# A change to a kernel

A Trainium2 kernel in raw Bass. Each change is traced through the code before it is run; then its result is given, and at the end why.

## The inputs

From the reference program:

~~~python
kernel_name = 'mk_adj_resnorm_d4_adj_r2_2f38fe'
~~~

The reference program's inputs, by name, type and shape:

~~~text
x: float32 [4096, 128]
adj: float32 [4096, 4096]
L0_gnn_W_msg: float32 [128, 128]
L0_gnn_b_msg: float32 [128]
L0_gnn_W_ih: float32 [384, 128]
L0_gnn_W_hh: float32 [384, 128]
L0_gnn_b_ih: float32 [384]
L0_gnn_b_hh: float32 [384]
L1_gnn_weight: float32 [128, 128]
L1_gnn_bias: float32 [128]
L2_gnn_Wq: float32 [128, 128]
L2_gnn_bq: float32 [128]
L2_gnn_Wk: float32 [128, 128]
L2_gnn_bk: float32 [128]
L2_gnn_Wv: float32 [128, 128]
L2_gnn_bv: float32 [128]
L2_gnn_Ws: float32 [128, 128]
L2_gnn_bs: float32 [128]
L2_gnn_Wb: float32 [384, 1]
L3_gnn_weight: float32 [128, 128]
L3_gnn_bias: float32 [128]
~~~

## The kernel

This version passes the check below. Parts that the changes do not touch are left out, as marked.

~~~python
from contextlib import ExitStack
import concourse.bass as bass
from concourse import mybir
F32 = mybir.dt.float32
F32R = mybir.dt.float32r
BF16 = mybir.dt.bfloat16
ALU = mybir.AluOpType
ACT = mybir.ActivationFunctionType
AX = mybir.AxisListType
P = 128
N = 4096
CONSTS = 6
WEIGHTS = 19
TILES = N // P
CHUNK = 512
CHUNKS = N // CHUNK
TPC = CHUNK // P
SLOTS = 8
JPS = TILES // SLOTS
H, C = 4, 32
BLOCK = 1024
BLOCKS = N // BLOCK
COLS = TPC * BLOCKS
UPB = BLOCK // P
SCORE_SCALE = 1.0 / float(C) ** 0.5
MASKED = -1.0e30
LOWEST = -1.0e20
LN_EPS = 1e-5
# ... lines 29 to 43 stand in the diff
    i = n * H + u // 2 + lead
    if i < COLS * H:
        return c, i // H, i % H
    return None if last_chunk else (c + 1, i // H - COLS, i % H)
class Steps:
    def __init__(self, *names):
        self.names = names
    def __call__(self, c, name):
        return c * len(self.names) + self.names.index(name) + 1
# ... lines 53 to 67 left out
    def bank(self, use):
        return self.BANKS[self.uses.index(use) % len(self.BANKS)]
# ... lines 70 to 81 left out
TURN_BANKS = TurnBanks()
# ... lines 83 to 85 left out
def build_program(nc, adj_cols, adj, x_tiles, x_t, w_msg, b_msg, w_ih, w_hh, b_ih, b_hh, w_gcn, b_gcn,
# ... lines 87 to 93 left out
    with ExitStack() as ctx:
        def sb(name, shape, dt=F32):
            return ctx.enter_context(nc.sbuf_tensor(name, shape, dt))
        def sem(name):
            return ctx.enter_context(nc.semaphore(name))
        k4 = sb("k4", [P, H, N], F32R)
        parts = sb("parts", [P, 2, CHUNK], F32R)
        stat_x = sb("stat_x", [P, TILES, P])
        stat_s = sb("stat_s", [P, TILES, P])
        arena = sb("arena", [P, 25600])
        ident = sb("ident", [P, P])
        wgcn = sb("wgcn", [P, P])
        wq = sb("wq", [P, P])
        wk = sb("wk", [P, P])
        wvs = sb("wvs", [P, 2 * P])
        whyp = sb("whyp", [P, P])
        bgcn = sb("bgcn", [P, P])
        bvs = sb("bvs", [P, 2 * P])
        wbo = sb("wbo", [P, P])
        wbr = sb("wbr", [P, P])
        hbias = sb("hbias", [P, P])
        small = sb("small", [P, 340])
        taken = [0]
# ... lines 117 to 122 left out
        minus_half, half, minus_one = cut(4), cut(4), cut(4)
        dinv = cut(TILES)
        deg = cut(4)
        deg_on = cut(4)
        bn6 = cut(24)
        mean_var = cut(8).rearrange("p (t k) -> p t k", k=2)
        rstd = cut(4)
# ... lines 130 to 132 left out
        blocksum = cut(32).rearrange("p (b k) -> p b k", b=2)
        rowmax, rowsum, noedge, rrow = cut(4), cut(4), cut(4), cut(4)
        mix = cut(16)
        mix2 = cut(16)
        zz, ez, beta = cut(4), cut(4), cut(4)
        xx, mm, mh, hh = cut(4), cut(4), cut(4), cut(4)
        s1, s2, s3, s4, s5, s6, s7 = [cut(4) for _ in range(7)]
        t1, t2, t3 = [cut(4) for _ in range(3)]
        RING = SLOTS * JPS * CHUNK
# ... lines 142 to 144 left out
        colsum = arena[:, RING + 10 * CHUNK:RING + 12 * CHUNK]
# ... lines 146 to 150 left out
        cols = arena[:, 0:4 * H * BLOCK].rearrange("p (s h n) -> p s h n", s=4, h=H)
        at = 4 * H * BLOCK
        turned = arena[:, at:at + 4 * CHUNK].rearrange("p (s n) -> p s n", s=4)
        at += 4 * CHUNK
        adj_in = arena[:, at:at + 2 * BLOCK].rearrange("p (s n) -> p s n", s=2)
        at += 2 * BLOCK
        maskbias = arena[:, at:at + BLOCK].bitcast(BF16).rearrange("p (s n) -> p s n", s=2)
        at += BLOCK
        o_t, wide, o_n, root_g, x2_g, y_g, x3_g, mx_g = [arena[:, at + i * CHUNK:at + (i + 1) * CHUNK]
                                                        for i in range(8)]
        x3_t = wide
        bank = ctx.enter_context(nc.psum_tensor("bank", [P, 8, CHUNK], F32))
        def tiles(ap):
            return ap.rearrange("p (t f) -> p t f", f=P)
        def per_tile(row, n=TPC):
            return row.unsqueeze(1).to_broadcast([P, n, P])
        x_in = sem("x_in")
# ... lines 168 to 176 left out
        gru_pe, gru_act, gru_dve, gru_pool = [sem(f"gru_{e}") for e in ("pe", "act", "dve", "pool")]
        gru_xt_in, gru_x1_out = sem("gru_xt_in"), sem("gru_x1_out")
        GP = Steps("degree", "msg", "r", "z", "n_in", "n_hid", "y_turned", "x1_turned", "support")
        GA = Steps("agg", "msg", "r", "z", "n", "x1_t")
        GV = Steps("degree", "deg_on", "hn", "rhn", "npre", "diff", "zdiff", "nz", "y", "bn6", "bn", "x1", "dinv", "scaled")
# ... lines 182 to 190 left out
        q4_landed = [sem(f"q4_landed{s}") for s in range(2)]
        bias_ready = sem("bias_ready")
        scores_ready = sem("scores_ready")
        masked_ready = sem("masked_ready")
        shift_ready = sem("shift_ready")
        exp_ready = sem("exp_ready")
        unit_turned = sem("unit_turned")
# ... lines 198 to 217 stand in the diff
        HA = Steps("agg", "uu", "tanh", "ln_a", "ln_b", "w", "ww", "tanh2")
        HV = Steps("y", "bn6", "bn", "out")
        HG = Steps("un", "un_max", "p", "un_inv", "fac", "wn", "wn_max", "p2", "wn_inv", "f2", "fh", "eps", "rstd")
        block = ctx.enter_context(nc.Block())
        @block.sync
        def _(sp):
# ... lines 224 to 247 left out
            def load_queries(c, t, fresh):
                if not (fresh and t < 2):
                    sp.wait_ge(scores_ready, (c * TPC + t - 1) * BLOCKS * H)
                for g in range(4):
                    sp.dma_start(parts[g * C:(g + 1) * C, t % 2, :].bitcast(F32).rearrange("p (h n) -> p h n", h=H),
                                 q4_dram[bass.ds(c, 1), g, :, :, t * P:(t + 1) * P].rearrange("o h c n -> (o c) h n")
                                 ).then_inc(q4_landed[t % 2], 16)
            def attention_loads(c, first):
                for m in range(COLS):
# ... lines 257 to 269 stand in the diff
            def store_x3(c):
                sp.wait_ge(att_dve, AV(c, "x3"))
                sp.dma_start(x3_dram[:, bass.ds(c * CHUNK, CHUNK)], x3_g).then_inc(att_x3_out, 16)
            sp.wait_ge(ring_multiplied, 2 * CHUNKS * SLOTS)
            sp.wait_ge(gcn_dve, CV(CHUNKS - 1, "root"))
            sp.wait_ge(gcn_q_out, 64 * CHUNKS)
            sp.wait_ge(gcn_k4_in, 64 * CHUNKS)
            sp.wait_ge(gcn_root_out, 16 * CHUNKS)
            sp.wait_ge(gcn_x2_out, 16 * CHUNKS)
            attention_loads(0, True)
            load_residuals(0)
            for m in range(COLS):
                if m % BLOCKS == 0:
                    load_queries(1, m // BLOCKS, False)
                load_mask(1, m, False)
                if m == 11:
                    store_x3(0)
            with sp.Fori(2, CHUNKS) as c:
                attention_loads(c, False)
            load_residuals(CHUNKS - 1)
            sp.wait_ge(unit_turned, CHUNKS * COLS * UPB)
# ... lines 291 to 294 left out
            sp.wait_ge(hyp_out, 16 * CHUNKS)
        @block.tensor
        def _(pe):
# ... lines 298 to 301 left out
            def product(layer, c, hooks):
                stat = stat_x if layer == 0 else stat_s
                for s in range(SLOTS):
# ... lines 305 to 310 left out
                    for hook in hooks.get(s, ()):
                        hook()
            def degree(c):
                pe.wait_ge(ring_summed, (c + 1) * SLOTS)
                for t in range(TPC):
                    for half_ in range(2):
                        last = pe.matmul(bank[:, 1, t:t + 1], colsum[:, half_ * CHUNK + t * P:half_ * CHUNK + (t + 1) * P],
                                         ones, start=(half_ == 0), stop=(half_ == 1))
                last.then_inc(gru_pe, 1)
            def message(c):
                pe.wait_ge(gru_act, GA(c, "agg"))
                pe.matmul(bank[:, 2, :], wmsg, agg_t, start=True, stop=True).then_inc(gru_pe, 1)
            def gates(c):
                pe.wait_ge(gru_act, GA(c, "msg"))
                pe.wait_ge(gru_xt_in, 16 * (c + 1))
                for g in range(2):
                    pe.matmul(bank[:, 3 + g, :], wih[:, g * P:(g + 1) * P], msg_t, start=True, stop=False)
                    pe.matmul(bank[:, 3 + g, :], whh[:, g * P:(g + 1) * P], xt_in, start=False,
                              stop=True).then_inc(gru_pe, 1)
                pe.matmul(bank[:, 5, :], wih[:, 2 * P:3 * P], msg_t, start=True, stop=True).then_inc(gru_pe, 1)
                pe.matmul(bank[:, 6, :], whh[:, 2 * P:3 * P], xt_in, start=True, stop=True).then_inc(gru_pe, 1)
            def turn_y(c):
                pe.wait_ge(gru_dve, GV(c, "y"))
                turn4(7, y_t).then_inc(gru_pe, 1)
            def turn_x1(c):
                pe.wait_ge(gru_dve, GV(c, "x1"))
                turn4(7, x_new).then_inc(gru_pe, 1)
            def support(c):
                pe.wait_ge(gru_act, GA(c, "x1_t"))
                pe.wait_ge(gru_dve, GV(c, "degree"))
                for t in range(TPC):
# ... lines 342 to 350 stand in the diff
            def turn_x2(c):
                pe.wait_ge(gcn_dve, CV(c, "x2"))
                turn4(1, x_new).then_inc(gcn_pe, 1)
            def project(c):
                pe.wait_ge(gcn_act, CA(c, "x2_t"))
                pe.matmul(bank[:, 3, :], wk[:, :], x_new_t, start=True, stop=True).then_inc(gcn_pe, 1)
                pe.matmul(bank[:, 4, :], wq[:, :], x_new_t, start=True, stop=True).then_inc(gcn_pe, 1)
                for t in range(TPC):
                    last = pe.matmul(bank[:, 5 + t // 2, (t % 2) * 256:(t % 2) * 256 + 256],
# ... lines 360 to 366 stand in the diff
                        hook()
            pe.wait_ge(x_in, 16)
# ... lines 369 to 371 left out
            with pe.Fori(1, CHUNKS) as c:
                pe.wait_ge(gru_act, GA(c - 1, "agg"))
# ... lines 374 to 380 stand in the diff
                pe.wait_ge(gcn_act, CA(c - 1, "agg"))
                product(1, c, gcn_hooks(c - 1))
# ... lines 383 to 406 left out
                    pe.wait_ge(tile_dve, TV((c - chunks) * TPC + prev[1] // BLOCKS - 1, "wide"))
                else:
                    pe.wait_ge(att_act, AA(c - chunks - 1, {"x3": "x3_t", "mx": "mx"}[prev[0]]))
            def turn_unit(c, n, u, first):
# ... lines 411 to 413 left out
                b_ = TURN_BANKS.bank(("unit", n, u))
# ... lines 415 to 449 left out
            def attention(c, first, last_chunk):
                for n in range(COLS):
                    for u in range(UPB):
                        ahead = head_ahead(c, n, u, SCORE_LEAD, last_chunk)
# ... lines 454 to 477 left out
            attention(CHUNKS - 1, False, True)
            def turn_u(c):
# ... lines 480 to 491 stand in the diff
            turn_u(last)
        @block.scalar
        def _(act):
# ... lines 495 to 578 left out
            def block_weights(c, t):
                g = c * TPC + t
                act.wait_ge(tile_dve, TV(g, "below"))
                act.activation(mix, mix, ACT.Exp, scale=SCORE_SCALE).then_inc(tile_act, 1)
# ... lines 583 to 588 left out
            def post_steps(c, x3_bank, mx_bank, wide_free):
                def beta_exp():
                    act.wait_ge(att_dve, AV(c, "zz"))
                    act.activation(ez, zz, ACT.Exp, scale=-1.0).then_inc(att_act, 1)
                def copy_x3():
                    act.wait_ge(att_pe, AP_(c, "x3_turned"))
                    act.wait_ge(tile_dve, TV(wide_free, "out"))
                    act.activation(x3_t, bank[:, x3_bank, :], ACT.Copy).then_inc(att_act, 1)
                def copy_mx():
                    act.wait_ge(att_pe, AP_(c, "mx"))
                    act.activation(mx_g, bank[:, mx_bank, :], ACT.Copy).then_inc(att_act, 1)
                def logs(name):
                    act.wait_ge(att_pool, AG(c, name))
                    act.activation(t1, s3, ACT.Ln, bias=1.0, scale=1.0).then_inc(att_act, 1)
                    act.activation(t2, s3, ACT.Ln, bias=1.0, scale=-1.0).then_inc(att_act, 1)
# ... lines 604 to 620 stand in the diff
                            elif not first:
                                copy_out(c - 1, TPC - 1)
                        if u not in VECTOR_UNITS:
                            copy_unit(c, n, u, first)
                        ahead = head_ahead(c, n, u, EXP_LEAD, last_chunk)
# ... lines 626 to 629 left out
            for i in range(EXP_LEAD):
                exponent(0, i // H, i % H)
            attention(0, True, False)
# ... lines 633 to 644 stand in the diff
                else:
                    act.wait_ge(hyp_dve, HV(c - 1, "y"))
                act.dma_start(res_in, x3_dram[:, bass.ds(c * CHUNK, CHUNK)]).then_inc(hyp_in, 16)
                act.wait_ge(ring_multiplied, (2 * CHUNKS + c + 1) * SLOTS)
# ... lines 649 to 660 left out
                for t in range(TPC):
                    last = act.activation(msg_t[:, t * P:(t + 1) * P], bank[:, 1, t * P:(t + 1) * P], ACT.Relu,
                                          scale=s5[:, t:t + 1])
# ... lines 664 to 670 left out
                act.activation(t1, s7, ACT.Tanh).then_inc(hyp_act, 1)
                act.wait_ge(hyp_dve, HV(c, "out"))
                act.dma_start(out[:, bass.ds(c * CHUNK, CHUNK)], x_new).then_inc(hyp_out, 16)
            hyperbolic(0, True)
            with act.Fori(1, CHUNKS) as c:
                hyperbolic(c, False)
        @block.vector
        def _(dve):
            def norm_stats(src, sem_, st, c):
                for t in range(TPC):
                    last = dve.bn_stats(bn6[:, 6 * t:6 * t + 6], src[:, t * P:(t + 1) * P])
                last.then_inc(sem_, 1)
                dve.wait_ge(sem_, st(c, "bn6"))
                dve.nop(nofuse=True)
                for t in range(TPC):
                    last = dve.bn_aggr(mean_var[:, t, :], bn6[:, 6 * t:6 * t + 6])
                last.then_inc(sem_, 1)
            def normalise(dst, src):
                for t in range(TPC):
                    last = dve.tensor_scalar(dst[:, t * P:(t + 1) * P], src[:, t * P:(t + 1) * P],
                                             mean_var[:, t, 0:1], rstd[:, t:t + 1], ALU.subtract, ALU.mult)
                return last
            dve.wait_ge(weights_in, 16 * WEIGHTS)
            dve.tensor_tensor(wbo[:, :], wbo[:, :], wb3, ALU.add).then_inc(bias_dve, 1)
            dve.tensor_tensor(wbr[:, :], wbr[:, :], wb3, ALU.subtract).then_inc(bias_dve, 1)
            dve.tensor_tensor(brz, bih[:, 0:2], bhh[:, 0:2], ALU.add).then_inc(bias_dve, 1)
# ... lines 697 to 703 left out
            def sum_slot(c, s, fresh):
# ... lines 705 to 707 left out
                if s == 0:
                    if not fresh:
                        dve.wait_ge(gru_pe, GP(c - 1, "degree"))
                    dve.tensor_tensor(colsum, lo, hi, ALU.add).then_inc(ring_summed, 1)
                else:
                    dve.wait_ge(ring_summed, c * SLOTS + s)
                    dve.tensor_tensor(colsum, colsum, lo, ALU.add).then_inc(half_summed, 1)
                    dve.wait_ge(half_summed, c * (SLOTS - 1) + s)
                    dve.tensor_tensor(colsum, colsum, hi, ALU.add).then_inc(ring_summed, 1)
            def gru_steps(c):
                def degree():
                    dve.wait_ge(gru_pe, GP(c, "degree"))
                    dve.tensor_scalar(deg, bank[:, 1, 0:4], 1.0, None, ALU.add).then_inc(gru_dve, 1)
                    dve.wait_ge(gru_dve, GV(c, "degree"))
                    dve.tensor_scalar(deg_on, deg, 0.0, None, ALU.is_gt).then_inc(gru_dve, 1)
                def gate():
                    dve.wait_ge(gru_pe, GP(c, "n_hid"))
                    dve.tensor_scalar(hn_t, bank[:, 6, :], bhh[:, 2:3], 0.5, ALU.add, ALU.mult).then_inc(gru_dve, 1)
                    dve.wait_ge(gru_dve, GV(c, "hn"))
                    dve.wait_ge(gru_act, GA(c, "r"))
                    dve.scalar_tensor_tensor(hn_t, r_t, 1.0, hn_t, ALU.add, ALU.mult).then_inc(gru_dve, 1)
                    dve.wait_ge(gru_dve, GV(c, "rhn"))
                    dve.tensor_tensor(hn_t, bank[:, 5, :], hn_t, ALU.add).then_inc(gru_dve, 1)
                def blend():
                    dve.wait_ge(gru_act, GA(c, "n"))
                    dve.tensor_tensor(y_t, xt_in, n_t, ALU.subtract).then_inc(gru_dve, 1)
                    dve.wait_ge(gru_dve, GV(c, "diff"))
                    dve.scalar_tensor_tensor(y_t, z_t, 1.0, y_t, ALU.add, ALU.mult).then_inc(gru_dve, 1)
                    dve.wait_ge(gru_dve, GV(c, "zdiff"))
                    dve.scalar_tensor_tensor(y_t, y_t, 0.5, n_t, ALU.mult, ALU.add).then_inc(gru_dve, 1)
                    dve.wait_ge(gru_dve, GV(c, "nz"))
                    dve.tensor_tensor(y_t, y_t, xt_in, ALU.add).then_inc(gru_dve, 1)
                def stats():
                    dve.wait_ge(gru_pe, GP(c, "y_turned"))
                    norm_stats(bank[:, 7, :], gru_dve, GV, c)
                def norm():
                    dve.wait_ge(gru_pool, GG(c, "rstd"))
                    normalise(x_new, bank[:, 7, :]).then_inc(gru_dve, 1)
                def scale():
                    dve.wait_ge(gru_pool, GG(c, "deg_pow"))
                    dcol = dinv[:, bass.ds(c * TPC, TPC)]
                    dve.tensor_tensor(dcol, deg, deg_on, ALU.mult).then_inc(gru_dve, 1)
                    dve.wait_ge(gru_dve, GV(c, "dinv"))
# ... lines 751 to 757 stand in the diff
                    for step in steps.get(s, ()):
# ... lines 759 to 766 left out
            def gcn(c):
# ... lines 768 to 773 left out
                for t in range(TPC):
                    s_ = slice(t * P, (t + 1) * P)
# ... lines 776 to 800 left out
            def mask(c, m, h, first):
                t, b = m // BLOCKS, m % BLOCKS
                if h == 0:
                    dve.wait_ge(bias_ready, c * COLS + m + 1)
                    if not (first and m < 4):
                        dve.wait_ge(unit_turned, (c * COLS + m - 3) * UPB)
                dve.wait_ge(scores_ready, (c * COLS + m) * H + h + 1)
                dve.nop(nofuse=True)
                i = b * H + h
                dve.tensor_tensor_reduce(out=cols[:, m % 4, h, :],
                                         in0=bank[:, 2 * (h % 2):2 * (h % 2) + 2, :].rearrange("p b n -> p (b n)"),
                                         in1=maskbias[:, m % 2, :], scale=1.0, scalar=LOWEST, op0=ALU.add,
                                         op1=ALU.max, accum_out=blockmax[:, t % 2, i:i + 1]).then_inc(masked_ready, 1)
                if h == H - 1:
                    dve.wait_ge(masked_ready, (c * COLS + m) * H + H)
                    dve.tensor_scalar(shift[:, t % 2, b * H:(b + 1) * H], blockmax[:, t % 2, b * H:(b + 1) * H],
                                      -SCORE_SCALE, None, ALU.mult).then_inc(shift_ready, 1)
            def copy_unit(c, n, u, first):
                k = n * UPB + u
                dve.wait_ge(unit_turned, c * COLS * UPB + k + 1)
                if not (first and k < 4):
                    dve.wait_ge(unit_used, c * COLS * UPB + k - 3)
                dve.tensor_copy(turned[:, k % 4, :], bank[:, TURN_BANKS.bank(("unit", n, u)), :]).then_inc(unit_copied_dve, 1)
            def below_max(c, t):
                g = c * TPC + t
                bm = blockmax[:, t % 2, :].rearrange("p (b h) -> p b h", h=H)
                dve.wait_ge(masked_ready, (g + 1) * BLOCKS * H)
                dve.tensor_reduce(rowmax, bm.rearrange("p b h -> p h b"), AX.X, ALU.max).then_inc(tile_dve, 1)
# ... lines 829 to 875 stand in the diff
                    normalise(x3_g, y_g).then_inc(att_dve, 1)
                def norm_x3():
                    dve.wait_ge(att_pool, AG(c, "x3sq"))
                    dve.tensor_reduce(xx, tiles(y_g), AX.X, ALU.add).then_inc(att_dve, 1)
# ... lines 880 to 908 stand in the diff
                    for u in range(UPB):
                        ahead = head_ahead(c, n, u, MASK_LEAD, last_chunk)
                        if u % 2 == 0 and ahead:
# ... lines 912 to 927 stand in the diff
                mask(0, i // H, i % H, True)
            attention(0, True, False)
# ... lines 930 to 940 stand in the diff
                dve.wait_ge(hyp_dve, HV(c, "y"))
                norm_stats(y_n, hyp_dve, HV, c)
                dve.wait_ge(hyp_pool, HG(c, "rstd"))
# ... lines 944 to 950 left out
        def _(pool):
# ... lines 952 to 965 left out
            def stage(sem_, st):
                def step(c, name, ins):
                    ins.then_inc(sem_, 1)
                    pool.wait_ge(sem_, st(c, name))
                    pool.nop(nofuse=True)
                return step
            def rsqrt_var(c, step):
                pool.nop(nofuse=True)
                step(c, "eps", pool.tensor_scalar(rstd, mean_var[:, :, 1], LN_EPS, None, ALU.add))
                step(c, "rstd", pool.tensor_tensor(rstd, rstd, minus_half, ALU.pow))
# ... lines 976 to 998 left out
            with pool.Fori(1, CHUNKS) as c:
                gcn(c)
            def mask_bias(c, m, first):
                pool.wait_ge(adj_landed[m % 2], 16 * (c * COLS // 2 + m // 2 + 1))
                if not (first and m < 2):
                    pool.wait_ge(masked_ready, (c * COLS + m - 1) * H)
                pool.nop(nofuse=True)
                pool.tensor_scalar(maskbias[:, m % 2, :], adj_in[:, m % 2, :], 0.0, MASKED, ALU.is_equal,
                                   ALU.mult).then_inc(bias_ready, 1)
            def post_steps(c):
                step = stage(att_pool, AG)
                def tt(name, out_, a, b, op):
                    step(c, name, pool.tensor_tensor(out_, a, b, op))
# ... lines 1012 to 1016 left out
                def beta_terms():
                    pool.wait_ge(tile_dve, TV(c * TPC + TPC - 1, "out"))
                    pool.wait_ge(att_in, 32 * (c + 1))
# ... lines 1020 to 1027 stand in the diff
                def x3sq():
                    pool.wait_ge(att_dve, AV(c, "x3"))
                    tt("x3sq", y_g, x3_g, x3_g, ALU.mult)
                def mx_terms():
                    pool.wait_ge(att_act, AA(c, "mx"))
                    pool.wait_ge(att_dve, AV(c, "xx"))
                    tt("mxsq", y_g, mx_g, mx_g, ALU.mult)
                    tt("mxhb", tiles(root_g), tiles(mx_g), per_tile(hbias[:, :]), ALU.mult)
                def norms():
# ... lines 1037 to 1042 left out
                def argument():
# ... lines 1044 to 1049 left out
                def coefficients():
# ... lines 1051 to 1062 left out
                    tt("den_inv", s3, s7, minus_one, ALU.pow)
                    ts("a_num", s6, s6, hb[:, 3:4], ALU.add)
                    tt("a_g", s6, s6, s4, ALU.mult)
# ... lines 1066 to 1073 stand in the diff
                    tt("hn", s1, hh, half, ALU.pow)
                    ts("hn_max", s1, s1, MIN_NORM, ALU.max)
                    ts("pn", s3, s1, MAX_NORM, ALU.min)
                def factor():
                    pool.wait_ge(att_act, AA(c, "ln_d"))
                    tt("fa", t1, t1, t2, ALU.subtract)
# ... lines 1080 to 1087 stand in the diff
                post = post_steps(c - 1) if not first else {}
                for n in range(COLS):
                    for half_ in range(2):
                        if half_ == 1:
                            ahead = n + BIAS_LEAD
                            if ahead < COLS:
# ... lines 1094 to 1101 stand in the diff
            with pool.Fori(1, CHUNKS - 1) as c:
                attention(c, False, False)
# ... lines 1104 to 1111 stand in the diff
                step(c, "un", pool.tensor_tensor(s2, s1, half, ALU.pow))
                step(c, "un_max", pool.tensor_scalar(s2, s2, MIN_NORM, None, ALU.max))
# ... lines 1114 to 1123 left out
                step(c, "fac", pool.tensor_tensor(s5, s5, t2, ALU.mult))
# ... lines 1125 to 1172 left out
~~~

## The check

Each version is built for the chip and then run in the instruction-level simulator with its race detector on. The run must end, and the outputs must be finite and agree with the reference within bounds. A version can fail by a data race, a semaphore race, a deadlock, NaN or inf, wrong values, a read of memory that it has not written, or a refusal by the build. The simulator fills memory that was never written with NaN and refuses most reads of bytes that still belong to an earlier tile.

## Change 1, to the kernel above

~~~diff
--- before.py
+++ after.py
@@ -29,15 +29,15 @@
 MIN_NORM = 1e-15
 MAX_NORM = 1.0 - 0.004
 ARTANH_MAX = 1.0 - 1e-7
-VECTOR_UNITS = (1, 4, 6)
+VECTOR_UNITS = (0, 2, 4, 6)
 SCORE_LEAD = 11
 MASK_LEAD = 10
 EXP_LEAD = 6
 BIAS_LEAD = 4
 USE_LAG = 3
 OUT_AT = 5
-X3_AT = (5, 3)
-MX_AT = (6, 3)
+X3_AT = (6, 5)
+MX_AT = (7, 5)
 def is_zero(c):
     return isinstance(c, int) and c == 0
 def head_ahead(c, n, u, lead, last_chunk):
@@ -198,20 +198,21 @@
         unit_copied_act = sem("unit_copied_act")
         unit_copied_dve = sem("unit_copied_dve")
         unit_used = sem("unit_used")
-        tile_pe, tile_act, tile_dve = sem("tile_pe"), sem("tile_act"), sem("tile_dve")
+        tile_pe, tile_act, tile_dve, tile_pool = [sem(f"tile_{e}") for e in ("pe", "act", "dve", "pool")]
         TP = Steps("turned")
         TA = Steps("weights", "copied")
-        TV = Steps("rowmax", "below", "wsum", "rowsum", "noedge", "guard", "recip", "mix", "wide", "out")
+        TV = Steps("rowmax", "below", "wide", "out")
+        TG = Steps("wsum", "pair", "rowsum", "noedge", "guard", "recip", "mix")
         att_pe, att_act, att_dve, att_pool = [sem(f"att_{e}") for e in ("pe", "act", "dve", "pool")]
         att_in, att_x3_out = sem("att_in"), sem("att_x3_out")
         AP_ = Steps("x3_turned", "mx")
         AA = Steps("ez", "x3_t", "mx", "ln_a", "ln_b", "tanh", "ln_c", "ln_d")
-        AV = Steps("zz", "one_ez", "beta", "y", "bn6", "bn", "x3", "xx", "mm", "mh", "scaled_bias", "h", "hh", "xt")
-        AG = Steps("zo", "zr", "z", "diff", "sum", "eps", "rstd", "x3sq", "mxsq", "mxhb",
+        AV = Steps("zz", "one_ez", "beta", "bn6", "bn", "x3", "xx", "mm", "mh", "hh")
+        AG = Steps("zo", "zr", "z", "diff", "sum", "root_b", "y", "eps", "rstd", "x3sq", "mxsq", "mxhb",
                    "xn", "xn_max", "mn", "mn_max", "xn_min", "a", "a_half", "xn_inv", "arg", "arg2",
                    "g_min", "mn_inv", "g", "g2", "x2", "xy", "xy2", "x2y2", "den", "den_max", "den_inv",
-                   "a_num", "a_g", "A", "b_num", "B", "hsq", "hn", "hn_max", "pn", "fa", "fa_half",
-                   "hn_inv", "fac")
+                   "a_num", "a_g", "A", "b_num", "B", "bias_b", "mx_a", "h", "hsq", "hn", "hn_max", "pn", "fa", "fa_half",
+                   "hn_inv", "fac", "xt")
         hyp_pe, hyp_act, hyp_dve, hyp_pool = [sem(f"hyp_{e}") for e in ("pe", "act", "dve", "pool")]
         hyp_in, hyp_out, hyp_sub = sem("hyp_in"), sem("hyp_out"), sem("hyp_sub")
         HP = Steps("turned")
@@ -257,13 +258,13 @@
                     if m % BLOCKS == 0:
                         load_queries(c, m // BLOCKS, first)
                     load_mask(c, m, first)
-                    if m == 5 and not first:
+                    if m == 3 and not first:
                         load_residuals(c - 1)
                     if m == 11 and not first:
                         store_x3(c - 1)
             def load_residuals(c):
                 if not is_zero(c):
-                    sp.wait_ge(att_dve, AV(c - 1, "xt"))
+                    sp.wait_ge(att_pool, AG(c - 1, "xt"))
                     sp.wait_ge(att_x3_out, 16 * c)
                 sp.dma_start(x2_g, x2_dram[:, bass.ds(c * CHUNK, CHUNK)]).then_inc(att_in, 16)
                 sp.dma_start(root_g, root_dram[:, bass.ds(c * CHUNK, CHUNK)]).then_inc(att_in, 16)
@@ -342,9 +343,9 @@
                     last = pe.matmul(bank[:, 1, t * P:(t + 1) * P], x_new_t[:, t * P:(t + 1) * P], wgcn[:, :],
                                      start=True, stop=True)
                 last.then_inc(gru_pe, 1)
-            def gru_hooks(c):
-                return {0: [lambda: degree(c), lambda: message(c)], 1: [lambda: gates(c)], 4: [lambda: turn_y(c)],
-                        5: [lambda: turn_x1(c)], 6: [lambda: support(c)]}
+            def gru_hooks(c, support_at=SLOTS - 1):
+                return {0: [lambda: degree(c), lambda: message(c)], 1: [lambda: gates(c)], 3: [lambda: turn_y(c)],
+                        5: [lambda: turn_x1(c)], support_at: [lambda: support(c)]}
             def turn_agg(c):
                 pe.wait_ge(gcn_act, CA(c, "agg"))
                 turn4(1, agg_t).then_inc(gcn_pe, 1)
@@ -360,7 +361,7 @@
                                      x_new_t[:, t * P:(t + 1) * P], wvs[:, :], start=True, stop=True)
                 last.then_inc(gcn_pe, 1)
             def gcn_hooks(c):
-                return {0: [lambda: turn_agg(c)], 3: [lambda: turn_x2(c)], 4: [lambda: project(c)]}
+                return {0: [lambda: turn_agg(c)], 4: [lambda: turn_x2(c)], 5: [lambda: project(c)]}
             def run(hooks):
                 for s in sorted(hooks):
                     for hook in hooks[s]:
@@ -374,7 +375,7 @@
                 product(0, c, gru_hooks(c - 1))
             pe.wait_ge(gru_act, GA(CHUNKS - 1, "agg"))
             pe.wait_ge(gru_dve, GV(CHUNKS - 2, "scaled"))
-            hooks = gru_hooks(CHUNKS - 1)
+            hooks = gru_hooks(CHUNKS - 1, support_at=6)
             hooks[6] = hooks[6] + [lambda: pe.wait_ge(gru_dve, GV(CHUNKS - 1, "scaled"))]
             product(1, 0, hooks)
             with pe.Fori(1, CHUNKS) as c:
@@ -480,12 +481,12 @@
                 pe.wait_ge(hyp_act, HA(c, "agg"))
                 turn4(1, agg_t).then_inc(hyp_pe, 1)
             last = CHUNKS - 1
-            pe.wait_ge(att_dve, AV(last - 1, "xt"))
+            pe.wait_ge(att_pool, AG(last - 1, "xt"))
             def final_out():
                 pe.wait_ge(tile_act, TA(last * TPC + TPC - 1, "copied"))
                 turn4(1, o_t).then_inc(tile_pe, 1)
             product(2, 0, {0: [final_out], 2: [lambda: turn_x3(last, 2)], 3: [lambda: mobius_product(last, 3)],
-                           6: [lambda: pe.wait_ge(att_dve, AV(last, "xt"))]})
+                           6: [lambda: pe.wait_ge(att_pool, AG(last, "xt"))]})
             with pe.Fori(1, CHUNKS) as c:
                 pe.wait_ge(hyp_act, HA(c - 1, "agg"))
                 product(2, c, {0: [lambda: turn_u(c - 1)]})
@@ -604,17 +605,14 @@
                 def arg_tanh():
                     act.wait_ge(att_pool, AG(c, "arg2"))
                     act.activation(s4, s4, ACT.Tanh).then_inc(att_act, 1)
-                return {(3, 3): beta_exp, (5, 4): copy_x3, (6, 4): copy_mx, (9, 3): lambda: logs("xn_min"),
-                        (10, 3): arg_tanh, (13, 7): lambda: logs("pn")}
+                return {(3, 3): beta_exp, (6, 6): copy_x3, (7, 6): copy_mx, (10, 7): lambda: logs("xn_min"),
+                        (11, 7): arg_tanh, (15, 5): lambda: logs("pn")}
             def attention(c, first, last_chunk):
                 post = {} if first else post_steps(c - 1, TURN_BANKS.bank(("x3",)), TURN_BANKS.bank(("mx",)), c * TPC)
                 for n in range(COLS):
                     for u in range(UPB):
-                        if n % BLOCKS == 0 and u == 0:
-                            if n > 0:
-                                block_weights(c, n // BLOCKS - 1)
-                            elif not first:
-                                block_weights(c - 1, TPC - 1)
+                        if n % BLOCKS == BLOCKS - 1 and u == 4:
+                            block_weights(c, n // BLOCKS)
                         if n % BLOCKS == 0 and u == 2:
                             if n > 0:
                                 copy_out(c, n // BLOCKS - 1)
@@ -633,12 +631,11 @@
             with act.Fori(1, CHUNKS - 1) as c:
                 attention(c, False, False)
             attention(CHUNKS - 1, False, True)
-            block_weights(CHUNKS - 1, TPC - 1)
             copy_out(CHUNKS - 1, TPC - 1)
             final = post_steps(CHUNKS - 1, 2, 3, TILES - 1)
             for place in sorted(final):
                 final[place]()
-            act.wait_ge(att_dve, AV(CHUNKS - 1, "xt"))
+            act.wait_ge(att_pool, AG(CHUNKS - 1, "xt"))
             def hyperbolic(c, first):
                 if first:
                     act.wait_ge(att_x3_out, 16 * CHUNKS)
@@ -751,7 +748,7 @@
                     dve.wait_ge(gru_pe, GP(c, "support"))
                     dve.tensor_tensor(stat_s[:, bass.ds(c * TPC, TPC), :], tiles(bank[:, 1, :]),
                                       dcol.unsqueeze(2).to_broadcast([P, TPC, P]), ALU.mult).then_inc(gru_dve, 1)
-                return {0: [degree], 2: [gate], 3: [blend], 4: [stats], 5: [norm], 6: [scale]}
+                return {0: [degree], 2: [gate, blend], 4: [stats], 5: [norm], 7: [scale]}
             def sums(c, fresh, steps):
                 for s in range(SLOTS):
                     sum_slot(c, s, fresh)
@@ -829,47 +826,29 @@
                 dve.wait_ge(tile_dve, TV(g, "rowmax"))
                 dve.tensor_tensor(mix.rearrange("p (b h) -> p b h", h=H), bm,
                                   rowmax.unsqueeze(1).to_broadcast([P, BLOCKS, H]), ALU.subtract).then_inc(tile_dve, 1)
-            def combine(c, t, b_):
+            def weigh(c, t, b_):
                 g = c * TPC + t
-                dve.wait_ge(tile_act, TA(g, "weights"))
-                dve.wait_ge(exp_ready, (g + 1) * BLOCKS * H)
-                dve.tensor_tensor(mix2, mix, blocksum[:, t % 2, :], ALU.mult).then_inc(tile_dve, 1)
-                dve.wait_ge(tile_dve, TV(g, "wsum"))
-                dve.tensor_reduce(rowsum, mix2.rearrange("p (b h) -> p h b", h=H), AX.X, ALU.add).then_inc(tile_dve, 1)
-                dve.wait_ge(tile_dve, TV(g, "rowsum"))
-                dve.tensor_scalar(noedge, rowsum, 0.0, None, ALU.is_equal).then_inc(tile_dve, 1)
-                dve.wait_ge(tile_dve, TV(g, "noedge"))
-                dve.tensor_tensor(rowsum, rowsum, noedge, ALU.add).then_inc(tile_dve, 1)
-                dve.wait_ge(tile_dve, TV(g, "guard"))
-                dve.reciprocal(rrow, rowsum).then_inc(tile_dve, 1)
-                dve.wait_ge(tile_dve, TV(g, "recip"))
-                dve.tensor_tensor(mix.rearrange("p (b h) -> p b h", h=H), mix.rearrange("p (b h) -> p b h", h=H),
-                                  rrow.unsqueeze(1).to_broadcast([P, BLOCKS, H]), ALU.mult).then_inc(tile_dve, 1)
-                dve.wait_ge(tile_dve, TV(g, "mix"))
+                dve.wait_ge(tile_pool, TG(g, "mix"))
                 dve.wait_ge(tile_pe, TP(g, "turned"))
                 dve.tensor_tensor(wide.rearrange("p (k f) -> p k f", f=C), bank[:, b_, :].rearrange("p (k f) -> p k f", f=C),
                                   mix.unsqueeze(2).to_broadcast([P, BLOCKS * H, C]), ALU.mult).then_inc(tile_dve, 1)
+            def add_blocks(c, t):
+                g = c * TPC + t
                 dve.wait_ge(tile_dve, TV(g, "wide"))
                 dve.tensor_reduce(o_n[:, t * P:(t + 1) * P].rearrange("p (f h) -> p h f", h=H),
                                   wide.rearrange("p (b h f) -> p h f b", b=BLOCKS, h=H), AX.X,
                                   ALU.add).then_inc(tile_dve, 1)
-            def post_steps(c, ahead=0):
+            def post_steps(c):
                 def beta_logit():
                     dve.wait_ge(att_pool, AG(c, "z"))
                     dve.tensor_reduce(zz, tiles(y_g), AX.X, ALU.add).then_inc(att_dve, 1)
-                def mix_root():
+                def gate():
                     dve.wait_ge(att_act, AA(c, "ez"))
                     dve.tensor_scalar(ez, ez, 1.0, None, ALU.add).then_inc(att_dve, 1)
                     dve.wait_ge(att_dve, AV(c, "one_ez"))
                     dve.reciprocal(beta, ez).then_inc(att_dve, 1)
-                    dve.wait_ge(att_dve, AV(c, "beta"))
-                    dve.wait_ge(att_pool, AG(c, "sum"))
-                    for t in range(TPC):
-                        s_ = slice(t * P, (t + 1) * P)
-                        last = dve.scalar_tensor_tensor(y_g[:, s_], root_g[:, s_], beta[:, t:t + 1], x2_g[:, s_],
-                                                        ALU.mult, ALU.add)
-                    last.then_inc(att_dve, 1)
-                    dve.wait_ge(att_dve, AV(c, "y"))
+                def stats():
+                    dve.wait_ge(att_pool, AG(c, "y"))
                     norm_stats(y_g, att_dve, AV, c)
                 def norm():
                     dve.wait_ge(att_pool, AG(c, "rstd"))
@@ -880,29 +859,14 @@
                 def norm_mx():
                     dve.wait_ge(att_pool, AG(c, "mxsq"))
                     dve.tensor_reduce(mm, tiles(y_g), AX.X, ALU.add).then_inc(att_dve, 1)
+                def bias_mx():
                     dve.wait_ge(att_pool, AG(c, "mxhb"))
                     dve.tensor_reduce(mh, tiles(root_g), AX.X, ALU.add).then_inc(att_dve, 1)
-                def mobius_sum():
-                    dve.wait_ge(att_pool, AG(c, "B"))
-                    for t in range(TPC):
-                        s_ = slice(t * P, (t + 1) * P)
-                        last = dve.tensor_scalar(root_g[:, s_], hbias[:, :], s7[:, t:t + 1], None, ALU.mult)
-                    last.then_inc(att_dve, 1)
-                    dve.wait_ge(att_dve, AV(c, "scaled_bias"))
-                    for t in range(TPC):
-                        s_ = slice(t * P, (t + 1) * P)
-                        last = dve.scalar_tensor_tensor(mx_g[:, s_], mx_g[:, s_], s6[:, t:t + 1], root_g[:, s_],
-                                                        ALU.mult, ALU.add)
-                    last.then_inc(att_dve, 1)
                 def norm_h():
                     dve.wait_ge(att_pool, AG(c, "hsq"))
                     dve.tensor_reduce(hh, tiles(y_g), AX.X, ALU.add).then_inc(att_dve, 1)
-                def log_map():
-                    dve.wait_ge(att_pool, AG(c, "fac"))
-                    dve.tensor_tensor(stat_s[:, bass.ds(c * TPC, TPC), :], tiles(mx_g),
-                                      s1.unsqueeze(2).to_broadcast([P, TPC, P]), ALU.mult).then_inc(att_dve, 1)
-                return {5: [beta_logit], 7: [mix_root], 9: [norm], 12: [norm_x3], 16: [norm_mx], 23: [mobius_sum],
-                        25: [norm_h], 30: [log_map]}
+                return {(2, 3): beta_logit, (3, 5): gate, (5, 1): stats, (6, 3): norm, (8, 1): norm_x3,
+                        (9, 5): norm_mx, (10, 1): bias_mx, (14, 3): norm_h}
             def attention(c, first, last_chunk):
                 post = post_steps(c - 1) if not first else {}
                 for n in range(COLS):
@@ -912,16 +876,17 @@
                             mask(*ahead, first and n < COLS - BLOCKS)
                         if u in VECTOR_UNITS:
                             copy_unit(c, n, u, first)
-                        if n % BLOCKS == 0 and u == 7:
-                            if n > 0:
-                                combine(c, n // BLOCKS - 1, TURN_BANKS.bank(("out", n)))
-                            elif not first:
-                                combine(c - 1, TPC - 1, TURN_BANKS.bank(("out", 0)))
-                        if n % BLOCKS == BLOCKS - 1 and u == 7:
+                        if n % BLOCKS == 0 and not (first and n == 0):
+                            done = (c, n // BLOCKS - 1) if n > 0 else (c - 1, TPC - 1)
+                            if u == 6:
+                                weigh(*done, TURN_BANKS.bank(("out", n)))
+                        if n % BLOCKS == 1 and u == 1 and not (first and n == 1):
+                            done = (c, n // BLOCKS - 1) if n > 1 else (c - 1, TPC - 1)
+                            add_blocks(*done)
+                        if n % BLOCKS == BLOCKS - 1 and u == 1:
                             below_max(c, n // BLOCKS)
-                        if u in (3, 7):
-                            for step in post.get(2 * n + u // 4, ()):
-                                step()
+                        if (n, u) in post:
+                            post[(n, u)]()
             dve.wait_ge(ring_multiplied, 2 * CHUNKS * SLOTS)
             dve.wait_ge(bias_dve, 6)
             for i in range(MASK_LEAD):
@@ -930,11 +895,11 @@
             with dve.Fori(1, CHUNKS - 1) as c:
                 attention(c, False, False)
             attention(CHUNKS - 1, False, True)
-            combine(CHUNKS - 1, TPC - 1, 1)
+            weigh(CHUNKS - 1, TPC - 1, 1)
+            add_blocks(CHUNKS - 1, TPC - 1)
             final = post_steps(CHUNKS - 1)
-            for slot in sorted(final):
-                for step in final[slot]:
-                    step()
+            for place in sorted(final):
+                final[place]()
             def hyperbolic(c):
                 dve.wait_ge(hyp_pool, HG(c, "fh"))
                 dve.tensor_tensor(y_n, msg_t, res_in, ALU.add).then_inc(hyp_dve, 1)
@@ -1020,8 +985,13 @@
                     tt("zo", tiles(y_g), tiles(o_n), per_tile(wbo[:, :]), ALU.mult)
                     tt("zr", tiles(mx_g), tiles(root_g), per_tile(wbr[:, :]), ALU.mult)
                     tt("z", y_g, y_g, mx_g, ALU.add)
+                def residual_terms():
                     tt("diff", root_g, root_g, o_n, ALU.subtract)
                     tt("sum", x2_g, x2_g, o_n, ALU.add)
+                def blend():
+                    pool.wait_ge(att_dve, AV(c, "beta"))
+                    tt("root_b", tiles(root_g), tiles(root_g), beta.unsqueeze(2).to_broadcast([P, TPC, P]), ALU.mult)
+                    tt("y", y_g, root_g, x2_g, ALU.add)
                 def rs():
                     pool.wait_ge(att_dve, AV(c, "bn"))
                     rsqrt_var(c, step)
@@ -1066,8 +1036,11 @@
                     tt("A", s6, s6, s3, ALU.mult)
                     ts("b_num", s7, s5, -1.0, ALU.mult, 1.0, ALU.add)
                     tt("B", s7, s7, s3, ALU.mult)
-                def hsq():
-                    pool.wait_ge(att_dve, AV(c, "h"))
+                def mobius_sum():
+                    tt("bias_b", tiles(root_g), per_tile(hbias[:, :]), s7.unsqueeze(2).to_broadcast([P, TPC, P]),
+                       ALU.mult)
+                    tt("mx_a", tiles(mx_g), tiles(mx_g), s6.unsqueeze(2).to_broadcast([P, TPC, P]), ALU.mult)
+                    tt("h", mx_g, mx_g, root_g, ALU.add)
                     tt("hsq", y_g, mx_g, mx_g, ALU.mult)
                 def norms_h():
                     pool.wait_ge(att_dve, AV(c, "hh"))
@@ -1080,8 +1053,24 @@
                     ts("fa_half", t1, t1, 0.5, ALU.mult)
                     tt("hn_inv", s1, s1, minus_one, ALU.pow)
                     tt("fac", s1, s1, t1, ALU.mult)
-                return {2: [beta_terms], 8: [rs], 10: [x3sq], 14: [mx_terms], 17: [norms], 19: [argument],
-                        21: [coefficients], 24: [hsq], 26: [norms_h], 28: [factor]}
+                    tt("xt", stat_s[:, bass.ds(c * TPC, TPC), :], tiles(mx_g), s1.unsqueeze(2).to_broadcast([P, TPC, P]),
+                       ALU.mult)
+                return {2: beta_terms, 3: residual_terms, 8: blend, 11: rs, 14: x3sq, 17: mx_terms, 21: norms,
+                        22: argument, 24: coefficients, 25: mobius_sum, 29: norms_h, 31: factor}
+            def block_mix(c, t):
+                g = c * TPC + t
+                step = stage(tile_pool, TG)
+                pool.wait_ge(tile_act, TA(g, "weights"))
+                pool.wait_ge(exp_ready, (g + 1) * BLOCKS * H)
+                step(g, "wsum", pool.tensor_tensor(mix2, mix, blocksum[:, t % 2, :], ALU.mult))
+                step(g, "pair", pool.tensor_tensor(mix2[:, 0:2 * H], mix2[:, 0:2 * H], mix2[:, 2 * H:4 * H], ALU.add))
+                step(g, "rowsum", pool.tensor_tensor(rowsum, mix2[:, 0:H], mix2[:, H:2 * H], ALU.add))
+                step(g, "noedge", pool.tensor_scalar(noedge, rowsum, 0.0, None, ALU.is_equal))
+                step(g, "guard", pool.tensor_tensor(rowsum, rowsum, noedge, ALU.add))
+                step(g, "recip", pool.tensor_tensor(rrow, rowsum, minus_one, ALU.pow))
+                step(g, "mix", pool.tensor_tensor(mix.rearrange("p (b h) -> p b h", h=H),
+                                                  mix.rearrange("p (b h) -> p b h", h=H),
+                                                  rrow.unsqueeze(1).to_broadcast([P, BLOCKS, H]), ALU.mult))
             pool.wait_ge(bias_dve, 6)
             pool.wait_ge(bias_act, 3)
             def attention(c, first, last_chunk):
@@ -1094,8 +1083,10 @@
                                 mask_bias(c, ahead, first)
                             elif not last_chunk:
                                 mask_bias(c + 1, ahead - COLS, False)
-                        for step in post.get(2 * n + half_, ()):
-                            step()
+                        if half_ == 1 and n % BLOCKS == BLOCKS - 1:
+                            block_mix(c, n // BLOCKS)
+                        if 2 * n + half_ in post:
+                            post[2 * n + half_]()
             for m in range(BIAS_LEAD):
                 mask_bias(0, m, True)
             attention(0, True, False)
@@ -1104,8 +1095,7 @@
             attention(CHUNKS - 1, False, True)
             final = post_steps(CHUNKS - 1)
             for slot in sorted(final):
-                for step in final[slot]:
-                    step()
+                final[slot]()
             def hyperbolic(c):
                 step = stage(hyp_pool, HG)
                 pool.wait_ge(hyp_act, HA(c, "uu"))
~~~

### Trace

1. The hunks in order.
- Constants: VECTOR_UNITS from (1,4,6) to (0,2,4,6); X3_AT to (6,5); MX_AT to (7,5).
- Steps: new `tile_pool`/TG. TV shrinks to rowmax, below, wide, out. AV shrinks to ten names. AG gains root_b, y, bias_b, mx_a, h, xt.
- Sync: `load_residuals` moves from m == 5 to m == 3 and waits for AG "xt".
- PE, GRU: `turn_y` moves from hook 4 to 3 (bank 7), and `support` from 6 to 7 (bank 1) except for the last chunk.
- PE, GCN: `turn_x2` moves to 4, `project` to 5. The xt waits move to `att_pool`.
- ACT: post places move, and `block_weights` goes to n%4==3, u==4.
- DVE, GRU: blend moves to 2, `scale` from 6 to 7.
- DVE, attention: `combine` splits into `weigh` and `add_blocks`. Several post steps leave for Pool.
- Pool: `residual_terms`, `blend`, `mobius_sum`, xt and `block_mix` arrive.

2. Counter order. DVE increments zz (2,3), one_ez and beta (3,5), bn6 and bn (5,1), x3 (6,3), xx (8,1), mm (9,5), mh (10,1), hh (14,3): the AV list exactly. Pool slots 2, 3, 8, 11, 14, 17, 21, 22, 24, 25, 29, 31 give the AG order, with bias_b, mx_a, h, hsq after B and xt last. TA alternates: weights at (3,4), copied at (4,2), weights at (7,4). TV per tile is rowmax and below at (3,1), wide at (4,6), out at (5,1). All agree.

3. `mix` and `blocksum`. Could ACT reuse `blocksum[:, t % 2, :]` while Pool still reads it for "wsum"? Tile t+2 starts at head 32. DVE masks head 32 at 4n+u/2+10=32, so n=5, u=4. `weigh` at (4,6) has already waited `TG(g, "mix")`, which follows wsum. The exponent needs that mask and its shift, so the chain orders it. The next `below` writes `mix` at (7,1), after `add_blocks` waited for wide. `mix2`, `rowsum`, `noedge` and `rrow` are now Pool-only, and each `step` waits for completion. All are SBUF operands, so Pool may take them.

4. `o_n`. Does `add_blocks(c,0)` at (5,1) overwrite `o_n` before Pool's diff and sum have read it? DVE no longer waits for AG "sum" directly. Before (5,1), `weigh(c,0)` waits for mix of that tile, produced in Pool slot 7. The sum step was awaited in slot 3. The WAR is covered.

5. `wide` is also `x3_t`. ACT writes it at (6,6) after out of tile 0 at (5,1). PE reads it in the Mobius product at (7,5). DVE writes `wide` again at (8,6), now ahead of `norm_mx` at (9,5). It waits `TP(g, "turned")`, a transpose near (8,5) by OUT_AT. The Trainium skill (TensorE page) says matmuls complete in program order, so that count covers the earlier product. This closes.

6. Attention deadlock. Pool slot 2n+1 needs heads up to 4n+11 masked, reached by DVE at (n,2).
- Slot 7 needs ACT (3,4), which needs DVE (3,1).
- Slot 11 needs bn at (5,1), which needs slot 8, which needs beta at (3,5).
- Slot 17 needs mx from (7,6) and xx from (8,1). DVE consumes it at (9,5).
- Slot 21 needs mh at (10,1), ACT (10,7) needs slot 21, slot 22 needs ACT (10,7), and ACT (11,7) needs slot 22.
- Slot 25 needs the tanh. DVE (14,3) needs slot 25, slot 29 needs hh, ACT (15,5) needs slot 29, and slot 31 needs ACT (15,5).
There is no backward edge. Sync at m == 3 may block on xt of chunk c-2, but `load_mask(c, 3)` is issued first. Pool's slot 31 then has the mask it wants.

7. GRU, `turn_y` at 3. DVE blend runs after `sum_slot(c,2)`, and `turn_x1` at 5 needs norm at DVE step 5. These advance together.

8. GRU, bank 1. Writers are `degree(c)`, `pe.matmul(bank[:, 1, t:t + 1], ...)`, and `support(c)`, which fills all of `bank[:, 1, ...]`. DVE `scale` reads `tiles(bank[:, 1, :])` in its "scaled" step. What keeps `degree(c)` from overwriting the support of chunk c-1?
- `degree(c)` runs in hook 0 of `product(0, c + 1)`, since the loop calls `product(0, c, gru_hooks(c - 1))`.
- Its only printed wait is `pe.wait_ge(ring_summed, (c + 1) * SLOTS)`.
- `sums` runs `sum_slot(c, s, fresh)` and then `steps.get(s)`. The wait on `GP(c - 1, "degree")` at s == 0 pairs `sums(c)` with the GRU steps of c-1.

9. Numbers for c=1, old code. In `sums(1)` DVE runs `sum_slot(1,6)`, then scale(0) reads bank 1, then `sum_slot(1,7)` raises `ring_summed` to 16. `degree(1)` waits for 16. Strict in-order DVE execution put the bank 1 read ahead of that count.

10. Same chunk, new code. DVE runs `sum_slot(1,7)`, `ring_summed` reaches 16, and only then does scale(0) wait for support(0) and read bank 1. PE runs slot 7 of `product(0,1)`, then support(0), whose increment frees the DVE read. It then enters the next trip with `pe.wait_ge(gru_act, GA(c - 1, "agg"))`, multiplies slot 0 and meets `degree(1)`. Its wait for 16 may already be satisfied before scale(0) starts. The count no longer says anything about the read.

11. Another ordering edge? The wait for `GV(CHUNKS - 2, "scaled")` stands after the loop, so it protects only the last transition. `sum_slot(2,0)` follows scale(0) on DVE, but would raise `ring_summed` to 17, which `degree(1)` does not require. `support` waits `GV(c, "degree")`, later than the write in question. GA "agg" would help only if ACT waited for "scaled" before it. ACT's GRU lines and the head of `product` are left out. No printed line supplies that dependency. The middle trip, c=4, is identical: `degree(4)` waits for 40, raised by `sum_slot(4,7)` before scale(3).

12. Consequence. PE's write of columns 0..3 is unordered with DVE's read of all 512 columns of one bank, in the same quadrants. The PSUM page of the Trainium skill makes two engines on one bank × quadrant a collision, even at disjoint columns; here bytes overlap too. Slot 0's multiplies make an actual overlap in time less likely, yet they are no synchronisation. A happens-before detector reports it regardless of timing.

13. GCN. `turn_x2` and `project` keep their waits on CV "x2" and CA "x2_t" and still precede the next chunk's hook 0. DVE's GCN body is partly left out. Nothing printed fails there. For the last GRU chunk `support_at=6` puts support and the wait for "scaled" before slot 7 reads the last `stat_s` tiles, so that part is sound.

14. Weighing. The attention rework closes on counters, aliases and waits. The GRU move of `scale` behind `sum_slot(c,7)` removes the only printed order between DVE's read of bank 1 and the next `degree` write. It appears from the second GRU trip, long before attention. The forecast is a data race on PSUM bank 1, with some doubt for the unseen ACT waits.

Verdict before the run: it fails with a data race (chance of passing: 21 in 100).

### Result

The version failed with a data race.

~~~text
PsumBankConflict: PSUM bank conflict (core 0): DVE READ(bank) and the earlier PE WRITE(bank) both use PSUM bank 1, partitions 0-31, and nothing orders them: the earlier instruction is PE instruction #101 and engine DVE is only synchronized with PE instructions through #91.
Prior Instruction I-795 :  PE Matmult out=[dt.float32@bank_set+514:[[4096, 128], [1, 1]]] in=[dt.float32@small_set+11:[[340, 128], [1, 1]], dt.float32@arena_set+22272:[[25600, 128], [1, 128]]] start_tensor_calc=False stop_tensor_calc=True tile_size=(128, 128) tile_position=(0, 0) 
Current Instruction I-7866 : DVE TensorTensor out=[dt.float32@stat_s_set:R[DVE_tmp_7871][[4096, 128], [1, 512]]] in=[dt.float32@bank_set+512:[[4096, 128], [1, 512]], dt.float32@small_set:R[DVE_tmp_7858][[340, 128], [1, 4], [0, 128]]] op=AluOpType.mult  update:S[gru_dve]++1
~~~

## Trying a fix

Steps 8 to 12 found it: the message pairs PE I-795, `degree`'s matmul into bank 1, with DVE I-7866, `scale`'s read; DVE knows PE only through #91, not #101. `degree(c)` must wait for the previous "scaled", for every trip and independently of `scale`'s slot.

~~~diff
--- before.py
+++ after.py
@@ -314,4 +314,5 @@
             def degree(c):
                 pe.wait_ge(ring_summed, (c + 1) * SLOTS)
+                pe.wait_ge(gru_dve, GV(c, "degree") - 1)
                 for t in range(TPC):
                     for half_ in range(2):
~~~

`GV(c, "degree") - 1` is 14c, exactly the count of `GV(c - 1, "scaled")`, and 0 for chunk 0. DVE's next increment needs `degree(c)`, so the count is not overrun. `support(c - 1)` precedes the wait on PE, so no cycle appears. The main risk is a second fault in the attention rework, which the run had not reached, or in left-out waits of the GRU and GCN moves. Chance of passing: 79 in 100.

The patched version passed the check.

The run confirms that the wait orders the bank 1 pair and that the whole version passes, attention rework included; the patched version was not run on a chip. The patch cures the fault. It gives up the overlap of `degree(c)` and PE's later work with `scale(c - 1)`. For the last chunk it repeats the wait for `GV(CHUNKS - 2, "scaled")`. No run tested the attention and GCN moves alone.

## Why change 1 failed

The line that decides is `return {0: [degree], 2: [gate, blend], 4: [stats], 5: [norm], 7: [scale]}`. Before the change, the read came ahead of the increment of `sum_slot(c, 7)`, so `degree`'s wait on `ring_summed` covered it without naming it.

The rule is the message's, and the PSUM page of the Trainium skill agrees: PE and DVE on one bank × quadrant need ordering. A chip can be harmed: a bank collision, or degree sums in columns 0 to 3 of the support.

The trace in hindsight. Steps 8 to 11 decided it, and their counts hold: 16 for `degree(1)`, 17 from `sum_slot(2,0)`, 40 for `degree(4)`.

Step 11 left the ACT lines and the head of `product` open; the message settles that no edge there orders the pair. Step 13 rested partly on DVE's left-out GCN body, and step 6 on left-out waits in the Pool post steps. The failing run stopped before the attention rework. The patched version keeps every move of the change and passes, which bears out both steps' forecasts in the simulator. The trace named no second fault, and none showed.

To carry over. When a PSUM read moves later on its engine, find every semaphore count that the bank's next writer waits for, directly or through a chain of waits, and check that the read still comes before an increment, on a compute instruction or an explicit drain of that engine, that at least one of those counts needs.
